# A change to a kernel

A Trainium2 kernel in Tile. Each change is traced through the code before it is run; then its result is given, and at the end why.

## The inputs

From the reference program:

~~~python
kernel_name = 'mk_prb_d2_jaxref_r8_89f004'
~~~

The reference program's inputs, by name, type and shape:

~~~text
L0_attn_x: float32 [2, 1024, 128]
L0_attn_bv_q: float32 [16, 8]
L0_attn_bv_k: float32 [16, 8]
L0_attn_bv_v: float32 [16, 8]
L0_ffn_gw: float32 [128, 32]
L0_ffn_gb: float32 [32]
L0_ffn_w1: float32 [32, 128, 64]
L0_ffn_b1: float32 [32, 64]
L0_ffn_w3: float32 [32, 128, 64]
L0_ffn_b3: float32 [32, 64]
L0_ffn_w2: float32 [32, 64, 128]
L0_ffn_b2: float32 [32, 128]
L0_ffn_sw1: float32 [128, 128]
L0_ffn_sb1: float32 [128]
L0_ffn_sw3: float32 [128, 128]
L0_ffn_sb3: float32 [128]
L0_ffn_sw2: float32 [128, 128]
L0_ffn_sb2: float32 [128]
L1_attn_pos_emb_k: float32 [256, 8]
L1_attn_Wq: float32 [128, 128]
L1_attn_Wk: float32 [128, 128]
L1_attn_Wv: float32 [128, 128]
L1_attn_Wproj: float32 [128, 128]
L1_ffn_gate_w: float32 [16, 128]
L1_ffn_gate_bias: float32 [16]
L1_ffn_gate_proj: float32 [16, 176, 128]
L1_ffn_up_proj: float32 [16, 176, 128]
L1_ffn_down_proj: float32 [16, 128, 176]
L1_ffn_shared_gate_w: float32 [352, 128]
L1_ffn_shared_up_w: float32 [352, 128]
L1_ffn_shared_down_w: float32 [128, 352]
~~~

## The kernel

This version passes the check below. Parts that the changes do not touch are left out, as marked.

~~~python
import math
from contextlib import ExitStack
from functools import partial
import concourse.bass as bass
import concourse.tile as tile
from concourse import mybir
from concourse.masks import make_identity
from concourse._compat import with_exitstack
F32 = mybir.dt.float32
AF = mybir.ActivationFunctionType
ALU = mybir.AluOpType
AX = mybir.AxisListType
PSUM = bass.MemoryType.PSUM
DRAM = bass.MemoryType.DRAM
P = 128
D = 128
B = 2
T = 1024
NT = T // P
TB = 512
NB = T // TB
H = 16
HD = D // H
NS = 4
NG = 4
EPS = 1e-5
BIG = 3.0e38
# ... lines 28 to 32 left out
WX = 4 * I1H + 2 * D
NBLK = (B * T * K1 + E1 * (P - 1)) // P
NTT = B * NT
W = 512
NEAR = 3 * P
RAD = 128
@with_exitstack
def fused_layers_kernel(ctx: ExitStack, tc: tile.TileContext, a: dict, out: bass.AP):
    nc = tc.nc
    const = ctx.enter_context(tc.tile_pool(name="const", bufs=1))
    l1w = ctx.enter_context(tc.tile_pool(name="w1pool", bufs=1, side="right"))
    moe_pool = tc.tile_pool(name="moe", bufs=2, side="right")
    moe = moe_pool.__enter__()
    dram = ctx.enter_context(tc.tile_pool(name="dram", bufs=1, space=DRAM))
    psum = {}
    def psum_pools(n_big, n_acc, n_ffn, n_sm):
        held = ExitStack()
        for name, n in (("big", n_big), ("acc", n_acc), ("ffn", n_ffn), ("sm", n_sm)):
            if n:
                psum[name] = held.enter_context(tc.tile_pool(name=f"ps_{name}{n_sm}", bufs=n, space=PSUM))
        return held
    def big():
        return psum["big"].tile([P, 2, TB], F32, tag="big", name="big")
    def acc():
        return psum["acc"].tile([P, TB], F32, tag="acc", name="acc")
    def small():
        if "sm" not in psum:
            return big()[:, 0, :]
        return psum["sm"].tile([P, TB], F32, tag="sm", name="sm")
    def quads(t):
        return t.rearrange("p (i c) -> p i c", c=P)
    banks = psum_pools(3, 1, 1, 0)
    l0_pool = tc.tile_pool(name="l0", bufs=1)
    l0 = l0_pool.__enter__()
    def load(pool, name, shape, src=None):
        t = pool.tile(shape, F32, tag=name, name=name, bufs=1)
        nc.sync.dma_start(t, a[name] if src is None else src)
        return t
    def load_row(pool, name, n):
        return load(pool, name, [P, n], a[name].partition_broadcast(P))
    xs = [l0.tile([P, NT, D], F32, tag=f"x{b}", name=f"x{b}") for b in range(B)]
# ... lines 74 to 96 left out
    sdw = moe.tile([P, 3, D], F32, tag="sdw", name="sdw", bufs=1)
# ... lines 98 to 103 left out
    pos = const.tile([P, 2 * RAD], F32, tag="pos", name="pos")
    for m in range(H):
        nc.sync.dma_start(pos[m * HD:(m + 1) * HD, :], a["posT"])
    ident = const.tile([P, P], F32, tag="ident", name="ident")
    make_identity(nc, ident)
    mask = const.tile([P, NS], F32, tag="mask", name="mask")
    nc.vector.tensor_reduce(
        mask, ident.rearrange("p (r s d) -> p s r d", r=NG, s=NS), AX.XY, ALU.add
    )
    def sign(src, name):
        pos_ = const.tile([P, 1], F32, tag=name + "p", name=name + "p")
        neg_ = const.tile([P, 1], F32, tag=name + "n", name=name + "n")
        sg = const.tile([P, 1], F32, tag=name + "s", name=name + "s")
        nc.vector.tensor_scalar(pos_, src, 0.0, None, ALU.is_gt)
        nc.vector.tensor_scalar(neg_, src, 0.0, None, ALU.is_lt)
        nc.vector.tensor_sub(sg, pos_, neg_)
        return sg
    sq, sk, sv = sign(bvq, "sq"), sign(bvk, "sk"), sign(bvv, "sv")
    sqk = const.tile([P, 1], F32, tag="sqk", name="sqk")
    nc.vector.tensor_mul(sqk, sq, sk)
    mqk = const.tile([P, NS], F32, tag="mqk", name="mqk")
    nc.vector.tensor_scalar(mqk, mask, sqk, None, ALU.mult)
    msv = const.tile([P, NS], F32, tag="msv", name="msv")
    nc.vector.tensor_scalar(msv, mask, sv, None, ALU.mult)
    posd = const.tile([P, 2 * RAD], F32, tag="posd", name="posd")
    lo_col, hi_col = pos[:, RAD:RAD + 1], pos[:, RAD - 1:RAD]
# ... lines 130 to 132 left out
    is_aux = const.tile([P, NS], F32, tag="is_aux", name="is_aux")
    not_aux = const.tile([P, NS], F32, tag="not_aux", name="not_aux")
    pick = const.tile([P, D], F32, tag="pick", name="pick")
    for s in range(NS):
        rows = ident.rearrange("p (r c) -> p r c", r=NG)[:, :, aux[s]:aux[s] + 1]
        nc.vector.tensor_reduce(is_aux[:, s:s + 1], rows, AX.XY, ALU.add)
        nc.vector.tensor_copy(
            pick.rearrange("p (r s d) -> p r s d", r=NG, s=NS)[:, :, s, :],
            rows.to_broadcast([P, NG, HD]),
        )
    nc.vector.tensor_scalar(not_aux, is_aux, -1.0, 1.0, ALU.mult, ALU.add)
    k_add = const.tile([P, 2, NS], F32, tag="k_add", name="k_add")
    for i, col in enumerate((lo_col, hi_col)):
        nc.vector.tensor_scalar(k_add[:, i, :], not_aux, col, None, ALU.mult)
        nc.vector.tensor_add(k_add[:, i, :], k_add[:, i, :], is_aux)
    rev = const.tile([P, E0], F32, tag="rev", name="rev")
    nc.gpsimd.iota(rev, [[-1, E0]], base=E0, channel_multiplier=0,
                   allow_small_or_imprecise_dtypes=True)
    ahead = l1w.tile([P, P], F32, tag="ahead", name="ahead")
    ones = l1w.tile([P, P], F32, tag="ones", name="ones")
    nc.gpsimd.memset(ones, 1.0)
    nc.gpsimd.affine_select(out=ahead, in_=ones, pattern=[[1, P]], compare_op=ALU.is_ge, fill=0.0,
                            base=-1, channel_multiplier=-1)
    lower = l1w.tile([P, E1, E1], F32, tag="lower", name="lower")
    nc.gpsimd.memset(lower, 1.0)
    nc.gpsimd.affine_select(out=lower, in_=lower, pattern=[[1, E1], [-1, E1]], compare_op=ALU.is_ge,
                            fill=0.0, base=-1, channel_multiplier=0)
    row_no = l1w.tile([P, 1], F32, tag="row_no", name="row_no")
    nc.gpsimd.iota(row_no, [[0, 1]], base=0, channel_multiplier=1, allow_small_or_imprecise_dtypes=True)
    filled = l1w.tile([P, NTT], F32, tag="filled", name="filled")
    nc.gpsimd.iota(filled, [[P, NTT]], base=0, channel_multiplier=0, allow_small_or_imprecise_dtypes=True)
    block_no = l1w.tile([P, NBLK], F32, tag="block_no", name="block_no")
    nc.gpsimd.iota(block_no, [[1, NBLK]], base=0, channel_multiplier=0, allow_small_or_imprecise_dtypes=True)
    zeros = const.tile([P, D], F32, tag="zeros", name="zeros")
    nc.gpsimd.memset(zeros, 0.0)
    def layernorm(x, xn, pool):
        st = pool.tile([P, NT, 6], F32, tag="ln_st", name="ln_st")
        mv = pool.tile([P, NT, 2], F32, tag="ln_mv", name="ln_mv")
# ... lines 171 to 173 left out
        var = pool.tile([P, NT], F32, tag="ln_var", name="ln_var")
        root = pool.tile([P, NT], F32, tag="ln_root", name="ln_root")
        t = pool.tile([P, NT], F32, tag="ln_t", name="ln_t")
        rstd = pool.tile([P, NT], F32, tag="ln_rstd", name="ln_rstd")
# ... lines 178 to 189 left out
    def transpose_tokens(xn, xT):
        for q in range(NB):
            ps = quads(small())
            for i in range(4):
                t = 4 * q + i
                nc.tensor.transpose(ps[:, i, :], xn[:, t * D:(t + 1) * D], ident)
            dst = quads(xT[:, q * TB:(q + 1) * TB])
            if q % 2:
                nc.scalar.copy(dst, ps)
            else:
                nc.vector.tensor_copy(dst, ps)
    def spread(col, n):
        return col.unsqueeze(2).to_broadcast([P, col.shape[1], n])
    def top_k(work, n_rows, n, k, pool, tag, each=None):
        picked = None if each else pool.tile([P, n_rows, n], F32, tag=tag + "p", name=tag + "p")
        best = pool.tile([P, n_rows], F32, tag=tag + "b", name=tag + "b")
        eq = pool.tile([P, n_rows, n], F32, tag=tag + "e", name=tag + "e")
        order = rev[:, E0 - n:E0].unsqueeze(1).to_broadcast([P, n_rows, n])
        for j in range(k):
            yield
            nc.vector.tensor_reduce(best, work, AX.X, ALU.max)
            nc.vector.tensor_tensor(eq, work, spread(best, n), ALU.is_equal)
            nc.vector.tensor_tensor(eq, eq, order, ALU.mult)
            yield
            nc.vector.tensor_reduce(best, eq, AX.X, ALU.max)
            if each:
                one = each[j]
            elif j == 0:
                one = picked
            else:
                one = pool.tile([P, n_rows, n], F32, tag=tag + "o", name=tag + "o")
            nc.vector.tensor_tensor(one, eq, spread(best, n), ALU.is_equal)
            if j and not each:
                nc.vector.tensor_add(picked, picked, one)
            if j < k - 1:
                nc.vector.scalar_tensor_tensor(work, one, -BIG, work, ALU.mult, ALU.add)
        return picked
    def top_groups(sc, n, g, k, pool, tag):
        v = sc.rearrange("p t (g m) -> p (t g) m", g=g)
        names = ["hi", "lo", "hj", "lj"]
        t = {m: pool.tile([P, NT * g], F32, tag=tag + m, name=tag + m) for m in names}
        nc.vector.tensor_tensor(t["hi"], v[:, :, 0], v[:, :, 1], ALU.max)
        nc.vector.tensor_tensor(t["lo"], v[:, :, 0], v[:, :, 1], ALU.min)
        nc.vector.tensor_tensor(t["hj"], v[:, :, 2], v[:, :, 3], ALU.max)
        nc.vector.tensor_tensor(t["lj"], v[:, :, 2], v[:, :, 3], ALU.min)
        yield
        nc.vector.tensor_tensor(t["lo"], t["lo"], t["lj"], ALU.max)
        nc.vector.tensor_tensor(t["lj"], t["hi"], t["hj"], ALU.min)
        nc.vector.tensor_tensor(t["lo"], t["lo"], t["lj"], ALU.max)
        nc.vector.tensor_tensor(t["hi"], t["hi"], t["hj"], ALU.max)
        gs = pool.tile([P, NT, g], F32, tag=tag + "gs", name=tag + "gs")
        nc.vector.tensor_add(gs.rearrange("p t g -> p (t g)"), t["hi"], t["lo"])
        return (yield from top_k(gs, NT, g, k, pool, tag + "k"))
    def gate_logits(xT, w, n):
        ps = small()[:, 0:NT * n].rearrange("p (t n) -> p t n", n=n)
        for i in range(NT):
            nc.tensor.matmul(ps[:, i, :], xT[:, i * P:(i + 1) * P], w, start=True, stop=True)
        return ps
    def combine_weights_out(cw, n, pool, rows, b):
        cwT = pool.tile([n, T], F32, tag="cwT", name="cwT", bufs=2)
        for q in range(NB):
            ps = quads(small())
            for i in range(4):
                nc.tensor.transpose(ps[0:n, i, :], cw[:, 4 * q + i, :], ident)
            nc.vector.tensor_copy(quads(cwT[:, q * TB:(q + 1) * TB]), ps[0:n])
        nc.sync.dma_start(rows[:, b * T:(b + 1) * T], cwT)
        return cwT
    def keep_rows(eng, dst, y, rows, first):
        if first:
            eng.tensor_scalar(dst, y, rows, None, ALU.mult)
        else:
            eng.scalar_tensor_tensor(dst, y, rows, dst, ALU.mult, ALU.add)
    units, opened, closed = [], [], [0]
    later = []
    def ffn_block(parts, xT, tok, yT, bias_mm, out_bias):
        held = {}
        for i, part in enumerate(parts):
            units.append((part, xT, tok, held, i == 0, i == len(parts) - 1, yT, bias_mm, out_bias))
    def open_unit():
        (m, wa, wb, w2m, ba, bb, rows), xT, tok = units[len(opened)][:3]
        if rows is not None:
            cb = moe.tile([P, TB], F32, tag="cb", name="cb", bufs=3)
            for lo, hi, src in rows:
                nc.sync.dma_start(cb[lo:hi, :], src[tok:tok + TB].partition_broadcast(hi - lo))
        hh = big()
        nc.tensor.matmul(hh[0:m, 0, :], wa, xT, start=True, stop=True)
        nc.tensor.matmul(hh[0:m, 1, :], wb, xT, start=True, stop=True)
        sg = moe.tile([P, TB], F32, tag="sg", name="sg")
        t = moe.tile([P, TB], F32, tag="t", name="t")
        h = moe.tile([P, TB], F32, tag="h", name="h", bufs=4)
        if ba is None:
            nc.scalar.activation(sg[0:m], hh[0:m, 0, :], AF.Sigmoid)
            nc.vector.tensor_mul(t[0:m], hh[0:m, 0, :], sg[0:m])
            nc.vector.tensor_mul(h[0:m], hh[0:m, 1, :], t[0:m])
        else:
            nc.scalar.activation(sg[0:m], hh[0:m, 0, :], AF.Sigmoid, bias=ba)
            nc.vector.scalar_tensor_tensor(t[0:m], hh[0:m, 0, :], ba, sg[0:m], ALU.add, ALU.mult)
            nc.vector.scalar_tensor_tensor(h[0:m], hh[0:m, 1, :], bb, t[0:m], ALU.add, ALU.mult)
        if rows is not None:
            nc.gpsimd.tensor_mul(h[0:m], h[0:m], cb[0:m])
        opened.append(h)
    def close_unit():
        (m, _, _, w2m, _, _, _), _, _, held, first, last, yT, bias_mm, out_bias = units[closed[0]]
        h = opened[closed[0]]
        opened[closed[0]] = None
        closed[0] += 1
        if first:
            held["y"] = psum["ffn"].tile([P, TB], F32, tag="ffn", name="ffn")
        y = held["y"]
        nc.tensor.matmul(y, w2m, h[0:m], start=first, stop=last and bias_mm is None)
        if last:
            yT = yT()
            if bias_mm is not None:
                nc.tensor.matmul(y, bias_mm[0], bias_mm[1], start=False, stop=True)
            if out_bias is not None:
                nc.vector.tensor_scalar(yT, y, out_bias, None, ALU.add)
            else:
                nc.scalar.copy(yT, y)
    cw0_rows = dram.tile([E0, B * T], F32, tag="cw0", name="cw0")
    slots_x = dram.tile([NBLK * P, D], F32, tag="slots_x", name="slots_x")
    wx = dram.tile([E1 * P, WX], F32, tag="wx", name="wx")
    slots_y = dram.tile([NBLK * P, D], F32, tag="slots_y", name="slots_y")
    xn0, xT0, cwT0 = {}, {}, {}
    def normed0(b):
        xn0[b] = l0.tile([P, T], F32, tag=f"xn{b}", name=f"xn{b}")
        layernorm(xs[b], xn0[b], l0)
    def turned0(b):
        xT0[b] = l0.tile([P, T], F32, tag=f"xT{b}", name=f"xT{b}")
        transpose_tokens(xn0[b], xT0[b])
    def gate0(b):
        ps = gate_logits(xT0[b], gw, E0)
        sc = l0.tile([P, NT, E0], F32, tag="sc", name="sc")
        red = l0.tile([P, NT], F32, tag="red", name="red")
        work = l0.tile([P, NT, E0], F32, tag="work", name="work")
        nc.vector.tensor_tensor(sc, ps, gb.unsqueeze(1).to_broadcast([P, NT, E0]), ALU.add)
        nc.vector.tensor_reduce(red, sc, AX.X, ALU.max)
        nc.vector.tensor_tensor(sc, sc, spread(red, E0), ALU.subtract)
        nc.scalar.activation(sc, sc, AF.Exp)
        nc.vector.tensor_reduce(red, sc, AX.X, ALU.add)
        nc.vector.reciprocal(red, red)
        nc.vector.tensor_tensor(sc, sc, spread(red, E0), ALU.mult)
        keep = yield from top_groups(sc, E0, G0, KG0, l0, "g0")
        drop = l0.tile([P, NT, G0], F32, tag="drop", name="drop")
        nc.vector.tensor_scalar(drop, keep, -1.0, BIG, ALU.add, ALU.mult)
        wide = [P, NT * G0, E0 // G0]
        kw = keep.rearrange("p t g -> p (t g)").unsqueeze(2).to_broadcast(wide)
        dw = drop.rearrange("p t g -> p (t g)").unsqueeze(2).to_broadcast(wide)
        w4 = work.rearrange("p t (g m) -> p (t g) m", g=G0)
        nc.vector.tensor_tensor(w4, sc.rearrange("p t (g m) -> p (t g) m", g=G0), kw, ALU.mult)
        nc.vector.tensor_tensor(w4, w4, dw, ALU.add)
        picked = yield from top_k(work, NT, E0, K0, l0, "e0")
        nc.vector.tensor_mul(picked, picked, sc)
        yield
        cwT0[b] = combine_weights_out(picked, E0, l0, cw0_rows, b)
    def blocks0(b):
        parts = [
            (P, w1[:, m * P:(m + 1) * P], w3[:, m * P:(m + 1) * P], w2[:, m, :], b1[:, m:m + 1],
             b3[:, m:m + 1], [(0, I0, cw0_rows[2 * m]), (I0, P, cw0_rows[2 * m + 1])])
            for m in range(M0)
        ] + [(P, sw1, sw3, sw2, sb1, sb3, None)]
        def output(q):
            yT0[b, q] = moe.tile([P, TB], F32, tag="yT", name="yT")
            return yT0[b, q]
        for q in range(NB):
            ffn_block(parts, xT0[b][:, q * TB:(q + 1) * TB], b * T + q * TB, partial(output, q),
                      (b2, cwT0[b][:, q * TB:(q + 1) * TB]), sb2)
    attn0, yT0, masked, y_of, at_of = {}, {}, {}, {}, {}
    steps0 = [(b, s, q, kt) for b in range(B) for s in range(NS) for q in range(NB)
              for kt in range(4 * (q + 1))]
    def scores0(i):
        b, s, q, kt = steps0[i]
        if kt == q == 0:
            masked[b, s] = l0.tile([P, T], F32, tag="qm", name="qm", bufs=2)
            nc.vector.tensor_scalar(masked[b, s], xT0[b], mqk[:, s:s + 1], None, ALU.mult)
            if s == 0:
                attn0[b] = l0.tile([P, T], F32, tag="attn", name="attn", bufs=2)
        off = max(0, kt * P - q * TB)
        halves = [big(), big()]
        for r in (2, 3, 0, 1):
            g = slice(32 * r, 32 * r + 32)
            nc.tensor.matmul(
                halves[r // 2][:, r % 2, off:TB], xT0[b][g, kt * P:(kt + 1) * P],
                masked[b, s][g, q * TB + off:(q + 1) * TB], start=True, stop=True,
            )
        at = l0.tile([P, NG, TB], F32, tag="at", name="at", bufs=2)
# ... lines 375 to 385 left out
        b, s, q, kt = steps0[i]
# ... lines 387 to 390 left out
        y, at = y_of[b, s, q], at_of.pop(i)
# ... lines 392 to 399 left out
    def added0(b):
        for q in range(NB):
            nc.gpsimd.tensor_add(yT0[b, q], yT0[b, q], attn0[b][:, q * TB:(q + 1) * TB])
    def merged0(b):
        x2s[b] = const.tile([P, NT, D], F32, tag=f"x2{b}", name=f"x2{b}")
        for q in range(NB):
            ps = quads(small())
            for i in range(4):
                nc.tensor.transpose(ps[:, i, :], yT0[b, q][:, i * P:(i + 1) * P], ident)
            nc.vector.tensor_add(x2s[b][:, 4 * q:4 * q + 4, :], xs[b][:, 4 * q:4 * q + 4, :], ps)
        xn1[b] = const.tile([P, T], F32, tag=f"xn1{b}", name="xn1")
        layernorm(x2s[b], xn1[b], l0)
    def turned1(b):
        xT1[b] = const.tile([P, T], F32, tag=f"xT1{b}", name=f"xT1{b}")
        transpose_tokens(xn1[b], xT1[b])
    chosen = [l1w.tile([P, NTT, E1], F32, tag=f"chosen{j}", name=f"chosen{j}") for j in range(K1)]
    share = l1w.tile([P, NTT, K1], F32, tag="share", name="share")
    def gate1(b):
        ps = gate_logits(xT1[b], gate_w, E1)
        sc = l1w.tile([P, NT, E1], F32, tag="sc", name="sc1")
        sf = l1w.tile([P, NT, E1], F32, tag="sf", name="sf1")
        red = l1w.tile([P, NT], F32, tag="red", name="red1")
# ... lines 422 to 439 left out
    slot_of = l1w.tile([P, NTT, K1], U32, tag="slot_of", name="slot_of")
    weight_row = l1w.tile([P, NBLK], U32, tag="weight_row", name="weight_row")
    def sort1():
        wide = [P, NTT, E1]
        some = l1w.tile(wide, F32, tag="some", name="some")
        at = l1w.tile(wide, F32, tag="at", name="at1")
        count = l1w.tile([P, 4, E1], F32, tag="count", name="count")
        n_tok, n_blk, start_, end_ = (count[:, i, :] for i in range(4))
        slot = l1w.tile([P, NTT, K1], F32, tag="slot", name="slot")
# ... lines 449 to 453 left out
        ps = small()
# ... lines 455 to 482 left out
        row = l1w.tile([P, NBLK], F32, tag="row", name="row")
# ... lines 484 to 493 left out
    def clear(i):
        n = min(4, NBLK - 4 * i)
        nc.sync.dma_start(slots_x[4 * i * P:(4 * i + n) * P, :].rearrange("(i p) d -> p i d", p=P),
                          zeros.unsqueeze(1).to_broadcast([P, n, D]))
    def regroup(i):
        by_row = wx.rearrange("(e p) w -> p e w", p=P)
        if i < 2:
            nc.sync.dma_start(by_row[:, :, i * I1:(i + 1) * I1],
                              a[("gproj", "uproj")[i]].rearrange("p (e w) -> p e w", e=E1))
        else:
            c = slice(2 * I1 + (i - 2) * D, 2 * I1 + (i - 1) * D)
            nc.sync.dma_start(wx.rearrange("(e p) w -> e p w", p=P)[:, 0:I1H, c],
                              a["dproj"].rearrange("(e j p) d -> j e p d", j=2, p=I1H)[i - 2])
            nc.sync.dma_start(by_row[I1H:P, :, c], zeros[I1H:P].unsqueeze(1).to_broadcast([P - I1H, E1, D]))
    scatters, fetched, last_exp = [], {}, {}
    def paced(d):
        tc.add_manual_dep(d.ins, last_exp["name"], mybir.DependencyInfo(
            mybir.DependencyClass.Sync, mybir.DependencyReason.SCHED_ONLY), reason="pace")
    def scatter(i):
        t, j = i // K1, i % K1
        x = xn1[t // NT][:, (t % NT) * D:(t % NT + 1) * D]
        d = nc.gpsimd.indirect_dma_start(
            slots_x[:, :], bass.IndirectOffsetOnAxis(ap=slot_of[:, t, j:j + 1], axis=0), x, None
        )
        tc.declare_no_dep(d.ins, group="scatters", reason="every choice has a slot of its own")
        tc.add_to_no_dep_group("scatters", d.ins)
        scatters.append(d.ins.name)
        paced(d)
    def gather(i):
        t, j = i // K1, i % K1
        y = pools["late"].tile([P, D], F32, tag="got", name="got", bufs=6)
        d = nc.gpsimd.indirect_dma_start(
            y, None, slots_y[:, :], bass.IndirectOffsetOnAxis(ap=slot_of[:, t, j:j + 1], axis=0)
        )
        paced(d)
        fetched[i] = y
    def gathered(i):
        t, j = i // K1, i % K1
        x = x2s[t // NT][:, t % NT, :]
        y = fetched.pop(i)
        nc.gpsimd.tensor_scalar(y, y, share[:, t, j:j + 1], None, ALU.mult)
        nc.gpsimd.tensor_add(x, x, y)
        if t < NT and j == K1 - 1 and t % 4 == 3:
            result(0, t // 4)
    def result(b, q):
        nc.sync.dma_start(out[b, q * TB:(q + 1) * TB, :].rearrange("(i p) d -> p i d", p=P),
                          x2s[b][:, 4 * q:4 * q + 4, :])
    held = {}
    block_w, block_x, block_xT, block_h, block_y = {}, {}, {}, {}, {}
    def fetch_w(i):
        if i >= NBLK:
            return
        if i % 6 < 4:
            t = const.tile([P, T], F32, tag=("xn10", "xn11", "xT10", "xT11")[i % 6], name="blockw")
        else:
            t = held["p"][i % 2][:, 0:T]
        nc.gpsimd.indirect_dma_start(
            t[:, 0:WX], None, wx[:, :], bass.IndirectOffsetOnAxis(ap=weight_row[:, i:i + 1], axis=0)
        )
        block_w[i] = t
    def fetch_x(g):
        if 4 * g >= NBLK:
            return
        n = min(4, NBLK - 4 * g)
        t = quads(held["p"][0][:, T + TB * (g % 2):T + TB * (g % 2 + 1)])
        d = nc.sync.dma_start(
            t[:, 0:n, :], slots_x[4 * g * P:(4 * g + n) * P, :].rearrange("(i p) d -> p i d", p=P)
        )
        for name in scatters:
            tc.add_manual_dep(d.ins, name, mybir.DependencyInfo(
                mybir.DependencyClass.Sync, mybir.DependencyReason.DATA), reason="any slot")
        block_x[g] = t
    def turn_x(g):
        if 4 * g >= NBLK:
            return
        n = min(4, NBLK - 4 * g)
        ps = quads(small())
        x = block_x.pop(g)
        for i in range(n):
            nc.tensor.transpose(ps[:, i, :], x[:, i, :], ident)
        t = quads(held["p"][1][:, T + TB * (g % 2):T + TB * (g % 2 + 1)])
        nc.scalar.copy(t[:, 0:n, :], ps[:, 0:n, :])
        block_xT[g] = t
    def hidden(i):
        w, xT = block_w[i], block_xT[i // 4][:, i % 4, :]
        ps = quads(small())[0:I1H]
        for j in range(4):
            nc.tensor.matmul(ps[:, j, :], w[:, j * I1H:(j + 1) * I1H], xT, start=True, stop=True)
        sg = w[0:I1H, WX:WX + 2 * P].rearrange("p (i c) -> p i c", c=P)
        h = pools["late"].tile([P, 2, P], F32, tag="bh", name="bh", bufs=3)[0:I1H]
        nc.scalar.activation(sg, ps[:, 0:2, :], AF.Sigmoid)
        nc.vector.tensor_mul(sg, ps[:, 0:2, :], sg)
        nc.vector.tensor_mul(h, ps[:, 2:4, :], sg)
        block_h[i] = h
    def outputs(i):
        g, n = i // 4, min(4, NBLK - i // 4 * 4)
        if i % 4 == 0:
            block_y[g] = quads(small())
        ps, h, w = block_y[g], block_h.pop(i), block_w.pop(i)
        for j in range(2):
            c = 4 * I1H + j * D
            nc.tensor.matmul(ps[:, i % 4, :], h[:, j, :], w[0:I1H, c:c + D], start=(j == 0), stop=(j == 1))
        if i % 4 == n - 1:
            t = quads(pools["late"].tile([P, TB], F32, tag="yu", name="by"))
            nc.scalar.copy(t[:, 0:n, :], ps[:, 0:n, :])
            nc.sync.dma_start(
                slots_y[4 * g * P:(4 * g + n) * P, :].rearrange("(i p) d -> p i d", p=P), t[:, 0:n, :]
            )
    def experts():
        held["p"] = [pools["late"].tile([P, NG * TB], F32, tag="p", name="room", bufs=2) for _ in range(2)]
        for i in range(4, 6):
            fetch_w(i)
        for g in range(2):
            fetch_x(g)
        turn_x(0)
        for i in range(NBLK + 2):
            if i < NBLK:
                hidden(i)
            if i >= 2:
                outputs(i - 2)
                fetch_w(i + 4)
            if i % 4 == 1:
                turn_x(i // 4 + 1)
                fetch_x(i // 4 + 2)
    yT1 = {}
    def folded1(b, q):
        ps = quads(small())
        for i in range(4):
            nc.tensor.transpose(ps[:, i, :], yT1[b, q][:, i * P:(i + 1) * P], ident)
        x = x2s[b][:, 4 * q:4 * q + 4, :]
        nc.vector.tensor_add(x, x, ps)
    def blocks1(b):
        parts = []
        for m in range(3):
            n = min(P, SH1 - m * P)
            parts.append((n, sgw[:, m * P:m * P + n], suw[:, m * P:m * P + n], sdw[0:n, m, :], None, None, None))
        def output(q):
            yT1[b, q] = moe.tile([P, TB], F32, tag="yT", name="yT")
            later.append([2, folded1, (b, q)])
            return yT1[b, q]
        for q in range(NB):
            ffn_block(parts, xT1[b][:, q * TB:(q + 1) * TB], b * T + q * TB, partial(output, q), None, None)
    groups = [(b, s, q) for b in range(B) for s in range(NS) for q in range(NB)]
    LEAD = 10
    full, head, near, qa, negmax, yacc, probs = {}, {}, {}, {}, {}, {}, {}
    attn = {}
    pools = {}
    N_BOUNCE = 10
    bounces = []
    def opened1():
        pools["l1"] = ctx.enter_context(tc.tile_pool(name="l1", bufs=1))
        for s in range(NS):
            for i in range(4):
                t = pools["l1"].tile([P, D], F32, tag=f"negmax{s}{i}", name=f"negmax{s}{i}")
                nc.gpsimd.memset(t, 0.0)
                negmax[s, i] = t
    def bounce_rows(i):
        t = dram.tile([NG, P, W], F32, tag=f"bounce{i}", name=f"bounce{i}")
        for r in range(NG):
            nc.sync.dma_start(t[r, :, 0:P - 1], zeros[:, 0:P - 1])
        bounces.append(t)
    def four_banks():
        if "sm" in psum:
            return [small() for _ in range(NG)]
        pairs = [big(), big()]
        return [pairs[r // 2][:, r % 2, :] for r in range(NG)]
    def rows_of(r):
        return slice(32 * r, 32 * r + 32)
    def projections(b):
        l1 = pools["l1"]
        qf = l1.tile([P, T], F32, tag="qf", name="qf")
        kf = l1.tile([P, T], F32, tag="kf", name="kf")
        v = l1.tile([P, NT, D], F32, tag="vf", name="vf")
        for q in range(NB):
            c = slice(q * TB, (q + 1) * TB)
            ps = small()
            nc.tensor.matmul(ps, wq, xT1[b][:, c], start=True, stop=True)
            nc.scalar.mul(qf[:, c], ps, 1.0 / math.sqrt(HD))
            ps = small()
            nc.tensor.matmul(ps, wk, xT1[b][:, c], start=True, stop=True)
            nc.vector.tensor_copy(kf[:, c], ps)
            ps = quads(small())
            for i in range(4):
                t = q * TB + i * P
                nc.tensor.matmul(ps[:, i, :], xT1[b][:, t:t + P], wv, start=True, stop=True)
            nc.scalar.copy(v[:, 4 * q:4 * q + 4, :], ps)
        full[b] = qf, kf, v
    def operands(b, s):
        l1 = pools["l1"]
        qf, kf, v = full[b]
        qs = l1.tile([P, T], F32, tag="qs", name="qs", bufs=2)
        nc.vector.tensor_scalar(qs, qf, mask[:, s:s + 1], None, ALU.mult)
        ks = []
        for i, name in enumerate(("kls", "khs")):
            t = l1.tile([P, T], F32, tag=name, name=name, bufs=2)
            nc.vector.tensor_scalar(t, kf, not_aux[:, s:s + 1], k_add[:, i, s:s + 1], ALU.mult, ALU.add)
            ks.append(t)
        vs = l1.tile([P, NT, D], F32, tag="vs", name="vs", bufs=2)
        nc.gpsimd.tensor_copy(vs, v)
        ones = vs.rearrange("p t (r c) -> p t r c", r=NG)[:, :, :, aux[s]:aux[s] + 1]
        nc.gpsimd.memset(ones, 1.0)
        head[b, s] = qs, ks[0], ks[1], vs
    n_rel = [0]
    def positions(n, pair):
        b, s, q = groups[n]
        l1 = pools["l1"]
        qs = head[b, s][0]
        ps = [t.rearrange("p (j w) -> p j w", j=2) for t in four_banks()]
        for j in range(2):
            t = q * TB + (2 * pair + j) * P
            for r in range(NG):
                g = rows_of(r)
                nc.tensor.matmul(ps[r][:, j, :], qs[g, t:t + P], posd[g, :], start=True, stop=True)
        rel = l1.tile([P, 2 * NG * NEAR], F32, tag="rel", name="rel")
        rel = rel.rearrange("p (j r w) -> p j r w", j=2, r=NG)
        for r in range(NG):
            nc.scalar.copy(rel[:, :, r, 0:2 * RAD], ps[r])
        for j in range(2):
            nc.vector.tensor_copy(
                rel[:, j, :, 2 * RAD:NEAR],
                rel[:, j, :, 2 * RAD - 1:2 * RAD].to_broadcast([P, NG, NEAR - 2 * RAD]),
            )
        for j in range(2):
            bounce = bounces[n_rel[0] % N_BOUNCE]
            n_rel[0] += 1
            nc.sync.dma_start(
                bounce[:, :, P - 1:P - 1 + NEAR].rearrange("r p w -> p r w"), rel[:, j, :, :]
            )
            slot = (4 * n + 2 * pair + j) % 10
            t = pools["l1" if slot < 6 else "late"].tile([P, NG, NEAR], F32, tag=f"near{slot}", name="near")
            skew = bass.AP(bounce.tensor, bounce.offset + P - 1, [[W - 1, P], [P * W, NG], [1, NEAR]])
            nc.sync.dma_start(t, skew)
            near[n, 2 * pair + j] = t
    def spans(lo, hi, cut):
        c = min(max(lo, cut), hi)
        return [(lo, c, 0)] * (lo < c) + [(c, hi, 1)] * (c < hi)
    maxima = {}
    def scan(n, i, half):
        b, s, q = groups[n]
        l1 = pools["l1"]
        qs, kl, kh, _ = head[b, s]
        qt = 4 * q + i
        ps = four_banks()
        lo, hi = 4 * half, 4 * half + 4
        for k0, k1, far in spans(lo, hi, qt + 2):
            for r in range(NG):
                g = rows_of(r)
                nc.tensor.matmul(
                    ps[r][:, (k0 - lo) * P:(k1 - lo) * P], qs[g, qt * P:(qt + 1) * P],
                    (kh if far else kl)[g, k0 * P:k1 * P], start=True, stop=True,
                )
        if half == 0:
            maxima[n, i] = l1.tile([P, NG, 4], F32, tag="maxima", name="maxima", bufs=3), []
        mx, used = maxima[n, i]
        n0, n1 = max(lo, qt - 1), min(hi, qt + 2)
        if n0 >= n1:
            pieces = [(lo, hi, False)]
        else:
            pieces = [(lo, n0, False)] * (lo < n0) + [(n0, n1, True)] + [(n1, hi, False)] * (n1 < hi)
        for k0, k1, close in pieces:
            slot = len(used)
            used.append(slot)
            for r in range(NG):
                part = ps[r][:, (k0 - lo) * P:(k1 - lo) * P]
                if close:
                    junk = l1.tile([P, NEAR], F32, tag="junk", name="junk")
                    w0 = (k0 - (qt - 1)) * P
                    nc.vector.tensor_tensor_reduce(
                        junk[:, 0:(k1 - k0) * P], part, near[n, i][:, r, w0:w0 + (k1 - k0) * P],
                        1.0, -BIG, ALU.add, ALU.max, mx[:, r, slot:slot + 1],
                    )
                else:
                    nc.vector.tensor_reduce(mx[:, r, slot:slot + 1], part, AX.X, ALU.max)
        if half == 1:
            out_ = negmax[s, i].rearrange("p (r c) -> p r c", r=NG)[:, :, aux[s]]
            nc.vector.tensor_reduce(out_, mx[:, :, 0:len(used)], AX.X, ALU.max, negate=True)
    def augment(n):
        b, s, q = groups[n]
        ps = small()
        for i in range(4):
            nc.tensor.matmul(
                ps[:, i * P:(i + 1) * P], negmax[s, i], ident, is_transpose=True, start=True, stop=True
            )
        t = pools["l1"].tile([P, TB], F32, tag="qa", name="qa", bufs=2)
        nc.vector.tensor_add(t, head[b, s][0][:, q * TB:(q + 1) * TB], ps)
        qa[n] = t
    def scores(n, kt):
        b, s, q = groups[n]
        _, kl, kh, _ = head[b, s]
        ps = [small() for _ in range(NG)]
        close = [i for i in range(4) if abs(4 * q + i - kt) <= 1]
        for r in range(NG):
            for i in close:
                w0 = (kt - (4 * q + i) + 1) * P
                nc.tensor.matmul(
                    ps[r][:, i * P:(i + 1) * P], near[n, i][:, r, w0:w0 + P], ident,
                    is_transpose=True, start=(i == close[0]), stop=False, skip_group_check=True,
                )
        cut = min(max(kt - 1 - 4 * q, 0), 4)
        parts = [(0, cut, kh)] * (cut > 0) + [(cut, 4, kl)] * (cut < 4)
        for m, (i0, i1, k) in enumerate(parts):
            for r in range(NG):
                g = rows_of(r)
                nc.tensor.matmul(
                    ps[r][:, i0 * P:i1 * P], k[g, kt * P:(kt + 1) * P], qa[n][g, i0 * P:i1 * P],
                    start=(m == 0 and not close), stop=(m == len(parts) - 1), skip_group_check=True,
                )
        p = pools["late"].tile([P, NG * TB], F32, tag="p", name="p", bufs=2)
        p = p.rearrange("p (r c) -> p r c", r=NG)
        for r in range(NG):
            e = nc.scalar.activation(p[:, r, :], ps[r], AF.Exp)
        last_exp["name"] = e.ins.name
        probs[n, kt] = p
    def values(n, kt, part):
        b, s, q = groups[n]
        vs = head[b, s][3]
        if kt == 0:
            yacc[n] = acc()
        y = yacc[n]
        for r in range(NG):
            nc.tensor.matmul(
                y[rows_of(r), part], vs[:, kt, rows_of(r)], probs[n, kt][:, r, part],
                start=(kt == 0), stop=(kt == NT - 1 and part.stop == TB),
            )
    def unload(n):
        b, s, q = groups[n]
        late = pools["late"]
        if s == q == 0:
            attn[b] = [late.tile([P, T], F32, tag=name, name=name) for name in ("attn1", "sums")]
        yu = late.tile([P, TB], F32, tag="yu", name="yu")
        nc.scalar.copy(yu, yacc[n])
        for dst, rows in zip(attn[b], (mask, is_aux)):
            keep_rows(nc.vector, dst[:, q * TB:(q + 1) * TB], yu, rows[:, s:s + 1], s == 0)
    def finish(b, q):
        y, sums = attn[b]
        for i in range(4):
            c = slice(q * TB + i * P, q * TB + (i + 1) * P)
            ps = small()
            nc.tensor.matmul(ps[:, 0:P], pick, sums[:, c], start=True, stop=True)
            inv = pools["late"].tile([P, P], F32, tag="inv", name="inv", bufs=2)
            nc.vector.reciprocal(inv, ps[:, 0:P])
            nc.vector.tensor_mul(y[:, c], y[:, c], inv)
    def project(b, q):
        y = attn[b][0]
        ps = quads(small())
        for i in range(4):
            c = slice(q * TB + i * P, q * TB + (i + 1) * P)
            nc.tensor.matmul(ps[:, i, :], y[:, c], wp, start=True, stop=True)
        x = x2s[b][:, 4 * q:4 * q + 4, :]
        nc.vector.tensor_add(x, x, ps)
        if b:
            result(b, q)
    begin = {}
    def at_step(t, f, *args):
        begin.setdefault(t, []).append((f, args))
    for n, (b, s, q) in enumerate(groups):
        t0 = 8 * n - LEAD
        if q == 0:
            if s == 0:
                at_step(t0 - 8, projections, b)
            at_step(t0 - 7, operands, b, s)
        for pair in range(2):
            at_step(0 if (n, pair) == (1, 1) else 8 * n - 13 + 4 * pair, positions, n, pair)
    for n, (b, s, q) in enumerate(groups):
        for m in range(8):
            if 8 * n - LEAD + m < 0:
                at_step(8 * n - LEAD + m, scan, n, m // 2, m % 2)
    at_step(-2, augment, 0)
    gates = {}
    def begin_gate(key, gen):
        gates[key] = gen
        next(gen)
    def go_on(key, last=False):
        for _ in gates[key]:
            if not last:
                return
    N_ATT, U0, HALF = len(steps0), 13, NB * (M0 + 1)
    N_PARTS0, N_PARTS1 = 15, 12
    extra = {}
    def at(c, f, *args):
        extra.setdefault(c, []).append((f, args))
    at(0, normed0, 0)
    at(0, turned0, 0)
# ... lines 877 to 887 left out
    at(26, blocks0, 1)
    m0 = U0 + HALF + 3
    at(m0, added0, 0)
    at(m0 + 1, merged0, 0)
    at(m0 + 5, turned1, 0)
    at(m0 + 6, begin_gate, (1, 0), gate1(0))
    for i in range(N_PARTS1):
        at(m0 + 7 + i, go_on, (1, 0))
    at(m0 + 9 + N_PARTS1, go_on, (1, 0), True)
    for i in range(N_BOUNCE):
        at(30 + i, bounce_rows, i)
    for i in range(-(-NBLK // 4)):
        at(30 + N_BOUNCE + i, clear, i)
    for i in range(4):
        at(60 + 4 * i, regroup, i)
    at(N_ATT, blocks1, 0)
    at(N_ATT + 2, added0, 1)
    at(N_ATT + 4, merged0, 1)
    at(N_ATT + 5, lambda: l0_pool.__exit__(None, None, None))
    at(N_ATT + 5, opened1)
    at(N_ATT + 9, turned1, 1)
    at(N_ATT + 9, blocks1, 1)
    LAST = N_ATT + 22
    for t in sorted(begin):
        if t < 0:
            for f, args in begin[t]:
                at(LAST + t * (LAST - N_ATT - 6) // -min(begin), f, *args)
    with tc.manual_schedule(engines={mybir.EngineType.PE}):
        c = 0
        while c < LAST or closed[0] < len(units):
            for f, args in extra.get(c, ()):
                f(*args)
            if c < N_ATT:
                scores0(c)
                due = max(0, c - U0 + 1)
                if due > HALF:
                    due = HALF + (due - HALF) * HALF // (N_ATT - U0 - HALF)
            else:
                due = len(units)
            fresh = len(opened) < due
            if fresh:
                open_unit()
            if 0 < c <= N_ATT:
                values0(c - 1)
            if closed[0] < len(opened) - 2 or (not fresh and c >= N_ATT and closed[0] < len(opened)):
                close_unit()
            for entry in list(later):
# ... lines 935 to 938 left out
            c += 1
        for _, f, args in later:
            f(*args)
    moe_pool.__exit__(None, None, None)
    banks.close()
    banks = psum_pools(0, 1, 0, 7)
    ctx.callback(banks.close)
    pools["late"] = ctx.enter_context(tc.tile_pool(name="late", bufs=1, side="right"))
    N_STEPS = 8 * len(groups)
    left, right, whole = slice(0, TB // 2), slice(TB // 2, TB), slice(0, TB)
    def is_near(t):
        if t >= N_STEPS:
            return False
        q = groups[t // 8][2]
        return any(abs(4 * q + i - t % 8) <= 1 for i in range(4))
    SORT, SCATTER, EXPERTS = 1, 26, 8 * len(groups) // B
    aside = {}
    def beside(t, f, *args):
        aside.setdefault(t, []).append((f, args))
    def routing():
        yield from gate1(1)
        yield from sort1()
    route = routing()
    def route_on(last=False):
        for _ in route:
            if not last:
                return
    for t in range(SORT, SCATTER - 1):
        for i in range(1 + t % 2):
            beside(t, route_on)
    beside(SCATTER - 1, route_on, True)
    for i in range(NTT * K1):
        beside(SCATTER + i // 2, scatter, i)
        beside(EXPERTS + 1 + 3 * i // 4, gather, i)
        beside(EXPERTS + 4 + 3 * i // 4, gathered, i)
    for i in range(4):
        beside(EXPERTS - 1, fetch_w, i)
    with tc.manual_schedule(engines={mybir.EngineType.PE}):
        for t in range(N_STEPS + 1):
            if t == EXPERTS:
                values(t // 8 - 1, NT - 1, whole)
                experts()
            before = begin.get(t, ())
            for f, args in before:
                if f is not positions:
                    f(*args)
            if t < N_STEPS:
                scores(t // 8, t % 8)
            n, kt = (t - 1) // 8, (t - 1) % 8
            halved = 0 < kt and t + 1 < N_STEPS and not is_near(t + 1) and not before
            if t and t != EXPERTS:
                values(n, kt, left if halved else whole)
            m = t + LEAD
            if m < N_STEPS:
                scan(m // 8, m % 8 // 2, m % 2)
            if halved:
                values(n, kt, right)
            for f, args in before:
                if f is positions:
                    f(*args)
            if (t + 2) % 8 == 0 and t + 2 < N_STEPS:
                augment((t + 2) // 8)
            for f, args in aside.get(t, ()):
                f(*args)
            n, k = (t - 9) // 8, (t - 9) % 8
            if t >= 9 and k == 0:
                unload(n)
            b, s, q = groups[min(max(n, 0), len(groups) - 1)]
            if t >= 9 and s == NS - 1 and n < len(groups):
                if k == 2:
                    finish(b, q)
                if k == 4:
                    project(b, q)
        unload(len(groups) - 1)
        finish(*groups[-1][::2])
        project(*groups[-1][::2])
def kernel(**inputs):
    import numpy as np
# ... lines 1017 to 1053 left out
    nc = bacc.Bacc("TRN2", target_bir_lowering=False, num_devices=1)
    arrays, args = {}, {}
    for name, v in laid.items():
        v = np.ascontiguousarray(v)
        arrays[f"in_{name}_dram"] = v
        args[name] = nc.dram_tensor(
            f"in_{name}_dram", v.shape, mybir.dt.from_np(v.dtype), kind="ExternalInput"
        ).ap()
    out = nc.dram_tensor("out_0_dram", (B, T, D), F32, kind="ExternalOutput").ap()
    with tile.TileContext(nc) as tc:
        fused_layers_kernel(tc, args, out)
    r = run_bass_kernel_spmd(nc, [arrays], core_ids=[0])
    return r.results[0]["out_0_dram"]
~~~

## The check

Each version is built for the chip and then run in the instruction-level simulator with its race detector on. The run must end, and the outputs must be finite and agree with the reference within bounds. A version can fail by a data race, a semaphore race, a deadlock, NaN or inf, wrong values, a read of memory that it has not written, or a refusal by the build. The simulator fills memory that was never written with NaN and refuses most reads of bytes that still belong to an earlier tile. Tile gives a tile its slot at its first write; tiles of one tag take their slots in the order in which the code first writes them, while other ready work may be reordered; a deadlock over slots is found when the kernel is built.

## Change 1, to the kernel above

~~~diff
--- before.py
+++ after.py
@@ -62,6 +62,7 @@
     def quads(t):
         return t.rearrange("p (i c) -> p i c", c=P)
     banks = psum_pools(3, 1, 1, 0)
+    early = ctx.enter_context(tc.tile_pool(name="early", bufs=1))
     l0_pool = tc.tile_pool(name="l0", bufs=1)
     l0 = l0_pool.__enter__()
     def load(pool, name, shape, src=None):
@@ -279,8 +280,9 @@
         h = moe.tile([P, TB], F32, tag="h", name="h", bufs=4)
         if ba is None:
             nc.scalar.activation(sg[0:m], hh[0:m, 0, :], AF.Sigmoid)
-            nc.vector.tensor_mul(t[0:m], hh[0:m, 0, :], sg[0:m])
-            nc.vector.tensor_mul(h[0:m], hh[0:m, 1, :], t[0:m])
+            nc.scalar.copy(t[0:m], hh[0:m, 1, :])
+            nc.vector.tensor_mul(sg[0:m], hh[0:m, 0, :], sg[0:m])
+            nc.gpsimd.tensor_mul(h[0:m], t[0:m], sg[0:m])
         else:
             nc.scalar.activation(sg[0:m], hh[0:m, 0, :], AF.Sigmoid, bias=ba)
             nc.vector.scalar_tensor_tensor(t[0:m], hh[0:m, 0, :], ba, sg[0:m], ALU.add, ALU.mult)
@@ -660,10 +662,9 @@
     def rows_of(r):
         return slice(32 * r, 32 * r + 32)
     def projections(b):
-        l1 = pools["l1"]
-        qf = l1.tile([P, T], F32, tag="qf", name="qf")
-        kf = l1.tile([P, T], F32, tag="kf", name="kf")
-        v = l1.tile([P, NT, D], F32, tag="vf", name="vf")
+        qf = early.tile([P, T], F32, tag="qf", name="qf")
+        kf = early.tile([P, T], F32, tag="kf", name="kf")
+        v = early.tile([P, NT, D], F32, tag="vf", name="vf")
         for q in range(NB):
             c = slice(q * TB, (q + 1) * TB)
             ps = small()
@@ -671,32 +672,33 @@
             nc.scalar.mul(qf[:, c], ps, 1.0 / math.sqrt(HD))
             ps = small()
             nc.tensor.matmul(ps, wk, xT1[b][:, c], start=True, stop=True)
-            nc.vector.tensor_copy(kf[:, c], ps)
+            nc.scalar.copy(kf[:, c], ps)
             ps = quads(small())
             for i in range(4):
                 t = q * TB + i * P
                 nc.tensor.matmul(ps[:, i, :], xT1[b][:, t:t + P], wv, start=True, stop=True)
             nc.scalar.copy(v[:, 4 * q:4 * q + 4, :], ps)
         full[b] = qf, kf, v
+    def queries(b, s):
+        qs = early.tile([P, T], F32, tag="qs", name="qs", bufs=2)
+        nc.vector.tensor_scalar(qs, full[b][0], mask[:, s:s + 1], None, ALU.mult)
+        head[b, s] = (qs,)
     def operands(b, s):
         l1 = pools["l1"]
-        qf, kf, v = full[b]
-        qs = l1.tile([P, T], F32, tag="qs", name="qs", bufs=2)
-        nc.vector.tensor_scalar(qs, qf, mask[:, s:s + 1], None, ALU.mult)
+        _, kf, v = full[b]
         ks = []
         for i, name in enumerate(("kls", "khs")):
             t = l1.tile([P, T], F32, tag=name, name=name, bufs=2)
-            nc.vector.tensor_scalar(t, kf, not_aux[:, s:s + 1], k_add[:, i, s:s + 1], ALU.mult, ALU.add)
+            nc.gpsimd.tensor_scalar(t, kf, not_aux[:, s:s + 1], k_add[:, i, s:s + 1], ALU.mult, ALU.add)
             ks.append(t)
         vs = l1.tile([P, NT, D], F32, tag="vs", name="vs", bufs=2)
         nc.gpsimd.tensor_copy(vs, v)
         ones = vs.rearrange("p t (r c) -> p t r c", r=NG)[:, :, :, aux[s]:aux[s] + 1]
         nc.gpsimd.memset(ones, 1.0)
-        head[b, s] = qs, ks[0], ks[1], vs
-    n_rel = [0]
-    def positions(n, pair):
+        head[b, s] += (*ks, vs)
+    n_rel, bounce_of = [0], {}
+    def by_position(n, pair):
         b, s, q = groups[n]
-        l1 = pools["l1"]
         qs = head[b, s][0]
         ps = [t.rearrange("p (j w) -> p j w", j=2) for t in four_banks()]
         for j in range(2):
@@ -704,7 +706,7 @@
             for r in range(NG):
                 g = rows_of(r)
                 nc.tensor.matmul(ps[r][:, j, :], qs[g, t:t + P], posd[g, :], start=True, stop=True)
-        rel = l1.tile([P, 2 * NG * NEAR], F32, tag="rel", name="rel")
+        rel = early.tile([P, 2 * NG * NEAR], F32, tag="rel", name="rel")
         rel = rel.rearrange("p (j r w) -> p j r w", j=2, r=NG)
         for r in range(NG):
             nc.scalar.copy(rel[:, :, r, 0:2 * RAD], ps[r])
@@ -714,16 +716,22 @@
                 rel[:, j, :, 2 * RAD - 1:2 * RAD].to_broadcast([P, NG, NEAR - 2 * RAD]),
             )
         for j in range(2):
-            bounce = bounces[n_rel[0] % N_BOUNCE]
+            bounce = bounce_of[n, pair, j] = bounces[n_rel[0] % N_BOUNCE]
             n_rel[0] += 1
             nc.sync.dma_start(
                 bounce[:, :, P - 1:P - 1 + NEAR].rearrange("r p w -> p r w"), rel[:, j, :, :]
             )
+    def near_by(n, pair):
+        for j in range(2):
+            bounce = bounce_of.pop((n, pair, j))
             slot = (4 * n + 2 * pair + j) % 10
             t = pools["l1" if slot < 6 else "late"].tile([P, NG, NEAR], F32, tag=f"near{slot}", name="near")
             skew = bass.AP(bounce.tensor, bounce.offset + P - 1, [[W - 1, P], [P * W, NG], [1, NEAR]])
             nc.sync.dma_start(t, skew)
             near[n, 2 * pair + j] = t
+    def positions(n, pair):
+        by_position(n, pair)
+        near_by(n, pair)
     def spans(lo, hi, cut):
         c = min(max(lo, cut), hi)
         return [(lo, c, 0)] * (lo < c) + [(c, hi, 1)] * (c < hi)
@@ -851,14 +859,10 @@
         if q == 0:
             if s == 0:
                 at_step(t0 - 8, projections, b)
+            at_step(t0 - 7, queries, b, s)
             at_step(t0 - 7, operands, b, s)
         for pair in range(2):
-            at_step(0 if (n, pair) == (1, 1) else 8 * n - 13 + 4 * pair, positions, n, pair)
-    for n, (b, s, q) in enumerate(groups):
-        for m in range(8):
-            if 8 * n - LEAD + m < 0:
-                at_step(8 * n - LEAD + m, scan, n, m // 2, m % 2)
-    at_step(-2, augment, 0)
+            at_step(8 * n - 13 + 4 * pair, positions, n, pair)
     gates = {}
     def begin_gate(key, gen):
         gates[key] = gen
@@ -901,17 +905,28 @@
     for i in range(4):
         at(60 + 4 * i, regroup, i)
     at(N_ATT, blocks1, 0)
+    at(N_ATT, projections, 0)
+    at(N_ATT, queries, 0, 0)
+    at(N_ATT + 1, by_position, 0, 0)
     at(N_ATT + 2, added0, 1)
+    at(N_ATT + 2, by_position, 0, 1)
     at(N_ATT + 4, merged0, 1)
     at(N_ATT + 5, lambda: l0_pool.__exit__(None, None, None))
     at(N_ATT + 5, opened1)
-    at(N_ATT + 9, turned1, 1)
+    for pair in range(2):
+        at(N_ATT + 5, near_by, 0, pair)
+    at(N_ATT + 5, operands, 0, 0)
+    at(N_ATT + 5, by_position, 1, 0)
+    at(N_ATT + 6, near_by, 1, 0)
+    at(N_ATT + 8, turned1, 1)
     at(N_ATT + 9, blocks1, 1)
-    LAST = N_ATT + 22
-    for t in sorted(begin):
-        if t < 0:
-            for f, args in begin[t]:
-                at(LAST + t * (LAST - N_ATT - 6) // -min(begin), f, *args)
+    for m in range(LEAD):
+        at(N_ATT + 7 + m, scan, m // 8, m % 8 // 2, m % 2)
+    at(N_ATT + 9, by_position, 1, 1)
+    at(N_ATT + 12, queries, 0, 1)
+    at(N_ATT + 12, operands, 0, 1)
+    LAST = N_ATT + 7 + LEAD
+    at(LAST - 2, augment, 0)
     with tc.manual_schedule(engines={mybir.EngineType.PE}):
         c = 0
         while c < LAST or closed[0] < len(units):
@@ -923,7 +938,8 @@
                 if due > HALF:
                     due = HALF + (due - HALF) * HALF // (N_ATT - U0 - HALF)
             else:
-                due = len(units)
+                due = 2 * HALF + (min(max(c - N_ATT - 1, 0), 2) if c < N_ATT + 7 else c - N_ATT - 4)
+            due = min(due, len(units))
             fresh = len(opened) < due
             if fresh:
                 open_unit()
@@ -951,7 +967,7 @@
             return False
         q = groups[t // 8][2]
         return any(abs(4 * q + i - t % 8) <= 1 for i in range(4))
-    SORT, SCATTER, EXPERTS = 1, 26, 8 * len(groups) // B
+    SORT, SCATTER, EXPERTS = 1, 33, 8 * len(groups) // B + 3
     aside = {}
     def beside(t, f, *args):
         aside.setdefault(t, []).append((f, args))
@@ -964,7 +980,7 @@
             if not last:
                 return
     for t in range(SORT, SCATTER - 1):
-        for i in range(1 + t % 2):
+        for i in range(1 + (t % 4 == 0)):
             beside(t, route_on)
     beside(SCATTER - 1, route_on, True)
     for i in range(NTT * K1):
@@ -974,9 +990,10 @@
     for i in range(4):
         beside(EXPERTS - 1, fetch_w, i)
     with tc.manual_schedule(engines={mybir.EngineType.PE}):
+        near_by(1, 1)
         for t in range(N_STEPS + 1):
             if t == EXPERTS:
-                values(t // 8 - 1, NT - 1, whole)
+                values((t - 1) // 8, (t - 1) % 8, whole)
                 experts()
             before = begin.get(t, ())
             for f, args in before:
@@ -985,7 +1002,7 @@
             if t < N_STEPS:
                 scores(t // 8, t % 8)
             n, kt = (t - 1) // 8, (t - 1) % 8
-            halved = 0 < kt and t + 1 < N_STEPS and not is_near(t + 1) and not before
+            halved = 0 < kt and t != EXPERTS and t + 1 < N_STEPS and not is_near(t + 1) and not before
             if t and t != EXPERTS:
                 values(n, kt, left if halved else whole)
             m = t + LEAD
~~~

### Trace

1. Hunks in order.
 - New left-side pool `early` (bufs=1), entered between `banks` and `l0`.
 - `open_unit`, `ba is None` branch: ScalarE copies `hh[0:m, 1, :]` to `t`, VectorE multiplies `sg` in place, GpSimd writes `h`.
 - `projections`: `qf`, `kf`, `vf` move to `early`; the `kf` copy moves to ScalarE.
 - `queries` is split from `operands`; `qs` moves to `early` (bufs=2), and `kls`/`khs` go to GpSimd.
 - `positions` is split into `by_position` (`rel` in `early`, `bounce_of` keys) and `near_by`.
 - Negative-step dispatch is replaced by a hand list at `N_ATT` to `N_ATT+16`; `due` is paced; `LAST = N_ATT + 17`.
 - `SCATTER` 33, `EXPERTS` 67, fewer `route_on` calls, `near_by(1, 1)` first in phase two, `values` at `EXPERTS` generalised, `halved` off at `EXPERTS`.

2. Pools. Does `early` break the stack? Left order is `const`, `early`, `l0`; `l0` is exited at 101 and `opened1` then places `l1` above `early`. Exit through `ctx` is last-in first-out. `early` holds 3 × 4096 (`qf`, `kf`, `vf`) + 2 × 4096 (`qs`) + 12288 (`rel`) = 32768 B. In phase two this only moves from `l1`. While `l0` lives it is new growth; a total cannot be formed, since `l0`'s weights are left out. The printed `l0` tiles (`x`, `xn`, `xT`, `cwT`, `qm`, `attn` at 8 KiB each, `at` at 16) come to about 64 KiB and `moe` to about 30 KiB against roughly 208 KiB, so no overflow shows.

3. Engines in `open_unit`. GpSimd reads `t` and `sg` and writes `h`, all SBUF, so the Trainium skill's rule that GpSimd cannot touch PSUM is met. ScalarE reads bank 1 of `hh` while VectorE reads bank 0; these are different banks, as `big` is `[P, 2, TB]` at 2 KiB each. `sg` is written by the activation before the in-place multiply. `close_unit` reads `h[0:m]`, exactly the rows written. In `operands`, GpSimd reads `kf` (SBUF) with two fp32 [P, 1] scalars of one dtype.

4. Pacing against `l0_pool.__exit__`. `steps0` has 2·4·(4+8) = 96 entries, so `N_ATT` = 96. Are all layer-0 units closed by 98, when `added0(1)` wants `yT0[1, 1]`? At c=95, `due` = HALF + (83−HALF)·HALF//(83−HALF) = 2·HALF; closing lags by two, so closed = 2H−2.
 - c=96: `due` is 2H+0, not fresh, closes to 2H−1.
 - c=97: again +0, closes to 2H.
 - c=98: `added0` finds both tiles. One layer-1 unit opens at 98, another at 99.
 - c=100: `merged0(1)` runs; +2 keeps it not fresh, so unit 2H closes; 101 closes 2H+1; 102 does nothing.
 - c=103: +3 opens the third; 104 opens the fourth; 105 opens the fifth and closes 2H+2.
 
 That last close is the first to take a `yT` slot, after `merged0` at 100 read the old one. `blocks1(1)` arrives at 105, and `due` reaches 2H+12 at 112. The loop runs on until `closed` equals `len(units)`. At most three units are open against four `h` slots.

5. Order of names in the hand list. `projections(0)` at 96 needs `xT1[0]`, made at `m0 + 5`; `queries(0,0)` follows in the same list. `by_position(0,0)` at 97 needs `bounces`, filled from step 30. At 101 the list order is exit, `opened1`, `near_by(0,0)`, `near_by(0,1)`, `operands(0,0)`, `by_position(1,0)`. `head[b, s] += (*ks, vs)` gives four entries before the first `scan` at 103 unpacks them. `near_by(1,0)` at 102 uses slots 4 and 5, in `l1`. `scan` m=8 at 111 reads `near[1, 0]`, present. `by_position(1,1)` is at 105; its slots 6 and 7 lie in `late`, hence `near_by(1, 1)` after `pools["late"]` is set. `scan` first needs `near[1, 2]` at t=2 (m=12).

6. Does `augment(0)` at 111 see the right `negmax`? Scans m=0..7 end at 110. m=8 at 111 is (1,0,half 0), which does not write `negmax`; the overwrite comes under `if half == 1`, at 112. `augment(0)` is traced before it.

7. Lost begin steps. For t<0 `begin` now goes undispatched: `projections` −18, `queries`/`operands` (0,0) −17 and (0,1) −1, positions of n=0 and 1 at −13, −9, −5, −1. All appear by hand, (0,1) at 108. Nothing from t=0 on is missing; `positions(2,0)` at t=3 uses the `qs` made at 108.

8. Bounces. `n_rel` gives 0..7 to groups 0 and 1, 8 and 9 to (2,0), and 0, 1 to (2,1) at t=7. The delayed read of 6 and 7 is traced at the start of phase two, before any rewrite. Row p, column c reads 127−p+c, at most 510, inside the written 0..510.

9. Slot reuse in `early`. `qs` for (0,2) at t=15 replaces (0,0), whose last reader is `augment(1)` at t=6. `qf`/`kf`/`vf` for b=1 at t=46 follow (0,3)'s readers at t=31. `kls` for (0,2) at t=15 must wait for `scores(1,7)`, traced in the same step; that PE work needs nothing from the new tile, so no cycle forms.

10. `EXPERTS` = 67 falls mid-group. `values(66 // 8, 66 % 8)` = (8, 2) is issued before `experts` takes both `p` slots; (8, 1) went at t=66. The accumulation in `acc` stays open across `experts`, but that bank has its own pool and `experts` uses only `small()`. No second issue follows: `t != EXPERTS` guards both the call and `halved`, and (8, 3) comes at 68. `unload(7)` at 65 has already read the previous accumulator.

11. Ranges. The old code needed scatters done by 63, so 26 + (16·K1−1)//2 ≤ 63 and K1 ≤ 4. Now the last scatter is at most 33+31 = 64, before 66. The last gather is 68+47 = 115 and the last `gathered` 118, inside 128. `result(1, 0)` at 125 follows the b=1 quarter's additions (71+35 = 106). `project(0,1)` at 69 precedes `result(0, 1)`.

12. Routing. `route_on` runs 31+7 = 38 times against 36 before, and `SCATTER - 1` exhausts the rest. Could `sort1` hold a PSUM tile across a yield that is now split over steps? Its lines are left out, so this stays unjudged.

13. Weighing. The riskiest new access is the `experts` room in tag `p` during an unfinished group, closed by `values((t - 1) // 8, (t - 1) % 8, whole)` before it. Left over are the unseen `l0` space and the unseen yields. The forecast is that the version passes.

Verdict before the run: it passes the check (chance of passing: 82 in 100).

### Result

The version passed the check. It also gave the right result on a Trainium2 chip.

## Why change 1 passed

A near version produced NaN or inf:

~~~text
NonfiniteError: dt.float32@sm_3720_set:[[512, 128], [1, 512]]_acted has 8 nonfinite elements, 0.01220703125%
~~~

From that version to this one:

~~~diff
--- before.py
+++ after.py
@@ -927,5 +927,5 @@
     at(N_ATT + 12, operands, 0, 1)
     LAST = N_ATT + 7 + LEAD
-    at(LAST - 1, augment, 0)
+    at(LAST - 2, augment, 0)
     with tc.manual_schedule(engines={mybir.EngineType.PE}):
         c = 0
~~~

The tightest spot is a reused buffer: `negmax[s, i]` is keyed by `s` and `i`, not by `q`. Groups 0 and 1 are (0, 0, 0) and (0, 0, 1), so both use `negmax[0, 0]`. `scan` writes it only under `if half == 1`.

The hand list puts scan m at `N_ATT + 7 + m`. Group 0's last scan, m=7, falls at `N_ATT + 14`; m=8 at `N_ATT + 15` is half 0 and does not write; m=9 at `N_ATT + 16` overwrites `negmax[0, 0]`. `LAST` is `N_ATT + 17`, so `at(LAST - 2, augment, 0)` reads at `N_ATT + 15`, after all four maxima are ready and before m=9.

The near version's `at(LAST - 1, augment, 0)` lands on `N_ATT + 16`. `at` appends, and the scan loop was registered first, so m=9 is traced ahead of `augment`. Tile keeps that order faithfully: there is no race, only another query tile's maxima added into `qa[0]`. The `AF.Exp` in `scores` then lacks its own row's bound. The message names an `_acted` value on an `sm` tile of 128 × 512 with 8 nonfinite elements, 8/65536 = 0.01220703125%, which fits exp overflowing; overflow as the mechanism is likely. The deciding rule comes from the code: the read must precede the next overwrite.

The trace in hindsight. Step 6 decided it: it placed m=7 at 110, `augment` and m=8 at 111 and the overwrite at 112, which is exactly the order that the near version broke. Step 13 nevertheless named the `experts` room as the riskiest access.

Step 5 is false at "`scan` first needs `near[1, 2]` at t=2 (m=12)": there `qt` = 6 and half 0 gives n0 = 5, n1 = 4, so no close piece; the first read is m=13 at t=3. The conclusion stands. Step 1's "fewer `route_on` calls" is false as a total: step 12's count of 38 against 36 is right, and only the calls per step thin out.

Step 2's space sum and step 12's yields rested on left-out lines; the build and simulator pass settle both for this version. No chip run of the near version is shown.

To carry over. When scheduled calls are moved by hand around a buffer keyed by fewer indices than its producer loops over, check that each consumer is traced after its own last write and before the next group's first overwrite, counting registration order within one step.
